# Sign-quantised causal attention, layer normalisation, and capacity-limited routed expert feed-forward layer

A Trainium2 kernel in raw Bass, and a series of changes to it. Each change is traced through the code, then its result is given.

The kernel first runs attention over 4 batches of 4 token groups: signs of `x` are transposed into `q_t`, scaled into `k_t`, and `scores` and `values` accumulate in PSUM while the scalar and vector engines form sigmoid weights as high and low parts. Groups are then normalised, routed by a small matmul, and scattered by indirect DMA into a DRAM buffer of expert slots. A second phase walks the 32 experts, with gate, up and down matmuls and a second normalisation. Five engine streams run in parallel, three of them over a PSUM tensor of 8 banks, where in the attention phase banks 0 to 3 hold scores and `M0` and `M1` (6 and 7) hold transposes. All ordering between engines and DMA queues comes from explicit semaphores whose counts grow over the whole run.

## The inputs

The reference program's inputs, by name, type and shape:

~~~text
L0_attn_x: float32 [4, 2048, 256]
L0_attn_bv_q: float32 [256]
L0_attn_bv_k: float32 [256]
L0_attn_bv_v: float32 [256]
L0_ffn_w_router: float32 [256, 32]
L0_ffn_w_gate: float32 [32, 256, 256]
L0_ffn_w_up: float32 [32, 256, 256]
L0_ffn_w_down: float32 [32, 256, 256]
~~~

## The kernel

This version passes the check below. Parts that the changes do not touch are left out, as marked.

~~~python
from contextlib import ExitStack
import numpy as np
import concourse.bass as bass
from concourse import mybir
ALU = mybir.AluOpType
ACT = mybir.ActivationFunctionType
AX_X = mybir.AxisListType.X
F32 = mybir.dt.float32
F32R = mybir.dt.float32r
BF16 = mybir.dt.bfloat16
U32 = mybir.dt.uint32
P = 128
EPS = 1e-5
MASKED = -30000.0
SKIP = 65536.0
NOBODY = 1 << 20
GT = 4
GQ = GT * P
WRING = 5
SB = 4
PV = SB
SUM = {0: (4, 4), 1: (13, 13), 2: (23, 24), 3: (40, 40)}
STATS = {3: 1, 0: 6, 1: 17, 2: 25}
NORM = {3: (6, 6, 7, 7), 0: (10, 11, 11, 11), 1: (21, 22, 23, 23), 2: (30, 31, 31, 32)}
TURN = {3: 5, 0: 11, 1: 20, 2: 29}
COPY = {3: 9, 0: 14, 1: 23, 2: 33}
ROUTE = {3: 6, 0: 12, 1: 24, 2: 30}
LCOPY = {3: 9, 0: 16, 1: 28, 2: 34}
LTURN = {3: 6, 0: 13, 1: 26, 2: 31}
PICK = {3: 9, 0: 16, 1: 29, 2: 33}
COUNT = {3: 8, 0: 17, 1: 28, 2: 34}
EXPS = {3: 14, 0: 18, 1: 31, 2: 35}
PLACE = {3: 11, 0: 20, 1: 30, 2: 38}
GATE = {3: (14, 15), 0: (18, 19), 1: (30, 30), 2: (37, 39)}
AHEAD = (0, 1)
SIGN = {2: 0, 3: 17, 0: 25, 1: 37}
PREP = {2: 6, 3: 17, 0: 35, 1: 36}
QUERY = {2: 7, 3: 20, 0: 26, 1: 39}
KEY = {1: (1, 3), 2: (8, 10), 3: (24, 24), 0: (31, 33)}
VHIGH = {2: 13, 3: 26, 0: 34, 1: 39}
def kernel_body(nc, x, bv_q, bv_k, bv_v, w_router, w_gate, w_up, w_down, out):
    B, T, D = x.shape
    E, _, F = w_gate.shape
    NT = B * T // P
    NG = T // GQ
    DC, FC = D // P, F // P
    N_TOK = B * T
    CAP = -(-5 * N_TOK // (4 * E))
    ROW = D + 2
    CT = -(-CAP // P)
    CFULL = CAP // P
    CREST = CAP - CFULL * P
    SLOTS = E * CAP
    ZR = 2
    assert NG == 4 and DC == 2 and FC == 2 and NT == 64 and CREST > 0 and E == 32
    STEPS = [(g, j) for g in range(NG) for j in range(GT * g + GT)]
    OFF = [0, 4, 12, 24]
    NS = len(STEPS)
    END = [OFF[g] + GT * g + GT for g in range(NG)]
    U = 4
    assert (E - 4) % U == 0
    out_rows = out.rearrange("b t d -> (b t) d")
    buf = nc.dram_tensor("expert_rows", [SLOTS, ROW], F32)
    buf_rows = buf.ap()
    with ExitStack() as ctx:
        def sb(name, shape, dt):
            return ctx.enter_context(nc.sbuf_tensor(name, shape, dt))
        def sem(name):
            return ctx.enter_context(nc.semaphore(name))
        ps = ctx.enter_context(nc.psum_tensor("ps", [P, 8, 512], F32))
# ... lines 71 to 112 left out
        UR = 2 * U
        raw = xall[:, 0:6 * UR, :].rearrange("p (s k) f -> p s k f", k=6)
        WK = 5
        w_h, w_l = (v_hl[:, n, 0:WK * 3, :].rearrange("p (s k) f -> p s k f", s=3) for n in range(2))
        r_flat = hl_ring[:, :, :, :].rearrange("p a r t -> p (a r t)")
        XN = DC * 2 * CAP
        x_h, x_l = (r_flat[:, n * 2 * XN:(n + 1) * 2 * XN].rearrange("p (s k t) -> p s k t", s=2, t=2 * CAP)
                    for n in range(2))
        HN = FC * CAP
# ... lines 122 to 127 left out
        RO = CT * ROW
# ... lines 129 to 138 left out
        NIDS = 2 * U
# ... lines 140 to 214 left out
        hl_ready = sem("hl_ready")
        h_ready = sem("h_ready")
        gu_done = sem("gu_done")
        y_done = sem("y_done")
        z_step = sem("z_step")
        zst_step = sem("zst_step")
        zmv_clear = sem("zmv_clear")
        zmv_ready = sem("zmv_ready")
        zr_step = sem("zr_step")
        zrs_ready = sem("zrs_ready")
        zq_step = sem("zq_step")
        root_ready = sem("root_ready")
        os_first = sem("os_first")
        ids_in = [sem(f"ids_in{i}") for i in range(NIDS)]
        os_ready = sem("os_ready")
        os_out = [sem(f"os_out{i}") for i in range(3)]
        def atleast(eng, s, value, settle=False):
            if isinstance(value, int) and value <= 0:
                return
            if settle and not isinstance(value, int):
                value = eng.to_reg(value)
                eng.wait_ge(consts, 11)
            eng.wait_ge(s, value)
        block = ctx.enter_context(nc.Block(no_gpsimd_drain=True))
        M0, M1 = 6, 7
        RN = 8
        logits = ps[:, M0, 0:GT * E].rearrange("p (i e) -> p i e", e=E)
        own_pos, over = (ps[:, M0, (GT + n) * E:(GT + n) * E + GT] for n in range(2))
        def x1_by_act(G, tiles):
            return G * GT + (min(tiles, GT // 2) if isinstance(G, int) and G == B * NG - 1 else tiles)
        def tiles_of(e):
            return range(CFULL + e % 2)
        def tiles_to(e):
            return (2 * CFULL + 1) * (e // 2) + CFULL * (e % 2)
        def stored(e):
            return 16 * sum(len(tiles_of(o)) for o in range(e % 3, e + 1, 3))
        def turned_cols(e):
            return (e % 2) * CAP, (e % 2) * CAP + CAP
        def sums(e, t):
            if e == E - 1 and t == 1:
                return ps[:, 0, 0:D]
            return ps[:, 6 + t // 2, (t % 2) * D:(t % 2 + 1) * D]
        def rest_cols(e):
            return (0, CREST) if e % 2 else (CFULL * P, CAP)
        def own_cols(e):
            return (CREST, CAP) if e % 2 else (0, CFULL * P)
        def cols(k):
            g, j = STEPS[k]
            return g, j, max(0, j - GT * g) * P
        @block.sync
        def _(sp):
            def load_x(b, q):
                src = x[b, q * GQ:(q + 1) * GQ, :].rearrange("(i p) d -> p i d", p=P)
                sp.dma_start(xall[:, bass.ds(b * (T // P) + GT * q, GT), :], src).then_inc(x_in[q], 16)
            for h, landed in enumerate((x_half, x_in[0])):
                src = x[0, h * GQ // 2:(h + 1) * GQ // 2, :].rearrange("(i p) d -> p i d", p=P)
                sp.dma_start(xall[:, h * GT // 2:(h + 1) * GT // 2, :], src).then_inc(landed, 16)
            load_x(0, 1)
            sp.dma_start(w_r[:, :, :], w_router.rearrange("(c p) e -> p c e", p=P)).then_inc(w_r_in, 16)
            for q in range(2, NG):
                load_x(0, q)
            sp.wait_ge(zero_step, 3)
            zrows = buf_rows.rearrange("(n p r) w -> n p (r w)", p=P, r=ZR)
            for n in range(SLOTS // (P * ZR)):
                sp.dma_start(zrows[n], zero).then_inc(zero_out, 16)
            def store_alone(G, par):
                atleast(sp, alone_ready, G + 1)
                dst = out_rows[bass.ds(G * GQ, GQ), :].rearrange("(i p) d -> p i d", p=P)
                sp.dma_start(dst, alone[:, par, :, :]).then_inc(alone_out[par], 16)
            def turn_signs(b, q):
                sp.wait_ge(sgn_ready, b * NG + q + 1)
                sp.wait_ge(scores_ready, (b - 1) * NS + min(NS, OFF[3] + GT * q + GT))
                sp.dma_start(q_t[:, q, :, :].rearrange("p c (i t) -> p (c i) t", t=P),
                             sgn[:, :, :, :].rearrange("p c i d -> p (c i d)"), transpose=True).then_inc(qt_in, 16)
            def next_x(b, q):
                sp.wait_ge(v_ready, (b - 1) * NG + q + 1)
                sp.wait_ge(sgn_ready, (b - 1) * NG + q + 1)
                load_x(b, q)
            for b in range(1, B):
                G = (b - 1) * NG
# ... lines 295 to 308 left out
            def load_raw(e):
                for n, w in enumerate((w_gate, w_up, w_down)):
                    sp.dma_start(raw[:, e % UR, 2 * n:2 * n + 2, :],
                                 w[e].rearrange("(c p) f -> p c f", p=P)).then_inc(raw_in[e % UR], 16)
            turn_signs(B - 1, 2)
            store_alone((B - 1) * NG - 1, (NG - 1) % 2)
            for e in range(U):
                sp.wait_ge(res_ready, 6 * (e + 1))
                load_raw(e)
            turn_signs(B - 1, 3)
            def load_xs(e):
                rows = buf_rows[e * CAP:e * CAP + CFULL * P, :]
                sp.dma_start(xs[:, e % U, 0:CFULL, :], rows.rearrange("(i p) w -> p i w", p=P))\
                    .then_inc(xs_in[e % U], 16)
# ... lines 323 to 332 left out
            def load_rest(m):
                for h in range(2):
                    e = 2 * m + h
                    sp.dma_start(xs[h * CREST:(h + 1) * CREST, m % U, CFULL, :],
                                 buf_rows[e * CAP + CFULL * P:(e + 1) * CAP, :]).then_inc(rest_in[m % U], 16)
# ... lines 338 to 373 left out
        def _(pool):
# ... lines 375 to 400 left out
            def values_signed(b, q):
                atleast(pool, x_in[q], (b + 1) * 16, settle=True)
                atleast(pool, v_ready, b * NG + q, settle=True)
                g_.tensor_tensor(v_f32, xall[:, bass.ds(b * (T // P) + GT * q, GT), :],
                                 bv_row[:, :].unsqueeze(1).broadcast_to([P, GT, D]), ALU.mult).then_inc(vs_ready, 1)
            def values_low(b, q):
                sl = slice(GT * q, GT * q + GT)
                atleast(pool, vh_ready, b * NG + q + 1, settle=True)
                g_.tensor_tensor(v_hl[:, 1, sl, :], v_f32, v_hl[:, 0, sl, :].bitcast(F32), ALU.subtract)\
                    .then_inc(v_ready, 1)
# ... lines 411 to 429 left out
            def rows_alone(G, half, par):
                atleast(pool, rstd_step, G * RN + RN, settle=True)
                atleast(pool, x1_ready, x1_by_act(G, GT), settle=True)
                atleast(pool, alone_out[par], half * 16, settle=True)
                g_.tensor_tensor(alone[:, par, :, :], xrow[:, par, :, 0:D],
                                 small[:, 5, :].unsqueeze(2).broadcast_to([P, GT, D]), ALU.mult)\
                    .then_inc(alone_ready, 1)
            def token_numbers(G, par):
                g_.tensor_copy(xrow[:, par, :, D + 1].bitcast(U32), tok[:, :]).then_inc(tok_step, 1)
                atleast(pool, tok_step, G * 2 + 1, settle=True)
                g_.tensor_scalar(tok[:, :], tok[:, :], float(GQ), None, ALU.add).then_inc(tok_step, 1)
                atleast(pool, tok_step, G * 2 + 2, settle=True)
            def scatter(G, par):
                atleast(pool, gate_ready, G + 1, settle=True)
                atleast(pool, slot_ready, G + 1, settle=True)
                for i in range(GT):
                    g_.indirect_dma_start(
                        out=buf_rows, out_offset=bass.IndirectOffsetOnAxis(ap=slot[:, par, i:i + 1], axis=0),
                        in_=xrow[:, par, i, :], in_offset=None, bounds_check=SLOTS - 1,
                        oob_is_err=False).then_inc(scattered[par], 16)
            def batch(b, first, last):
                n = b * NG
                if not first:
                    rstd(n - 1, 1)
                    values_low(b, 1)
                    rows_alone(n - 1, 2 * b - 1, 1)
                    token_numbers(n - 1, 1)
                rstd(n, 0)
                values_signed(b, 2)
                values_low(b, 2)
                rows_alone(n, 2 * b, 0)
                token_numbers(n, 0)
                if not first:
                    scatter(n - 1, 1)
                rstd(n + 1, 1)
                values_signed(b, 3)
                if first:
                    pool.wait_ge(zero_out, 16 * (SLOTS // (P * ZR)))
                rows_alone(n + 1, 2 * b, 1)
                token_numbers(n + 1, 1)
                scatter(n, 0)
                rstd(n + 2, 0)
                values_low(b, 3)
                if not last:
                    values_signed(b + 1, 0)
                rows_alone(n + 2, 2 * b + 1, 0)
                token_numbers(n + 2, 0)
                scatter(n + 1, 1)
                if not last:
                    values_low(b + 1, 0)
                    pool.wait_ge(gate_step, 3 * (n + 2) + 2)
                    values_signed(b + 1, 1)
                if not last:
                    scatter(n + 2, 0)
            pool.wait_ge(consts, 11)
            pool.wait_ge(bv_row_ready, 1)
            pool.wait_ge(x_half, 16)
            g_.tensor_tensor(v_f32[:, 0:1, :], xall[:, 0:1, :], bv_row[:, :].unsqueeze(1), ALU.mult)\
                .then_inc(vs_first, 1)
            pool.wait_ge(key_first, 1)
            pool.wait_ge(x_in[0], 16)
            g_.tensor_tensor(v_f32[:, 1:GT, :], xall[:, 1:GT, :],
                             bv_row[:, :].unsqueeze(1).broadcast_to([P, GT - 1, D]), ALU.mult).then_inc(vs_ready, 1)
            pool.wait_ge(v_first, 1)
            pool.wait_ge(v_ready, 1)
            values_signed(0, 1)
            values_low(0, 1)
            batch(0, True, False)
            for b in range(1, B - 1):
                batch(b, False, False)
            batch(B - 1, False, True)
            last = (B - 1) * NG
            def second_rstd(R, n):
                e, p = R * U + n, n % 2
                ct, q = CFULL + p, e % 3
                pool.wait_ge(zmv_ready, tiles_to(e + 1))
                g_.tensor_scalar(zrs[:, q, 0, 0:ct], zmv[:, q, 0:ct, 1], EPS / 4, None, ALU.add).then_inc(zr_step, 1)
                g_.tensor_tensor(zrs[:, q, 3, 0:ct], zmv[:, q, 0:ct, 0], mone[:, 0:ct], ALU.mult).then_inc(zr_step, 1)
                pool.wait_ge(zr_step, 3 * e + 2)
# ... lines 509 to 511 left out
                g_.tensor_tensor(zrs[:, q, 2, 0:ct], zrs[:, q, 3, 0:ct], zrs[:, q, 1, 0:ct], ALU.mult)\
                    .then_inc(zrs_ready, 1)
            def store(R, n, tiles):
                e, p = R * U + n, n % 2
                pool.wait_ge(ids_in[e % NIDS], 16 * (1 + 2 * p) * (e // NIDS + 1))
# ... lines 517 to 534 left out
            def turn(R, n):
                if n >= 3:
                    store(R, n - 3, range(1))
                if n >= 2:
                    second_rstd(R, n - 2)
                if n >= 3:
                    store(R, n - 3, tiles_of(n - 3)[1:])
# ... lines 542 to 549 left out
            RL = (E - 4) // U
            turn(RL, 3)
            store(RL, 1, range(1))
            second_rstd(RL, 2)
            store(RL, 1, tiles_of(1)[1:])
            store(RL, 2, tiles_of(2))
            store(RL, 3, tiles_of(3))
            for o in range(E - 3, E):
                pool.wait_ge(os_out[o % 3], stored(o))
        @block.scalar
        def _(act):
            s_ = nc.scalar
            for n, v in enumerate((bv_q, bv_k)):
                act.dma_start(bvec[:, n, :], v.rearrange("(c p) -> p c", p=P),
                              allow_slow_non_contiguous=True).then_inc(bvec_in, 16)
            act.dma_start(bv_row[:, :], bv_v.partition_broadcast(P)).then_inc(bv_row_in, 16)
            act.wait_ge(consts, 11)
            s_.activation(spare[:, :], spare[:, :], ACT.Sigmoid).then_inc(table_ready, 1)
            def signs(b, q):
                act.wait_ge(x_in[q], (b + 1) * 16)
                if b > 0:
                    atleast(act, qt_in, 16 * ((b - 1) * NG + q))
                atleast(act, sgn_turned, min(b * NG + q, NG))
                s_.activation(sgn[:, :, :, :].rearrange("p c i d -> p i c d"),
                              xall[:, bass.ds(b * (T // P) + GT * q, GT), :].rearrange("p i (c d) -> p i c d", d=P),
                              ACT.Sign)\
                    .then_inc(sgn_ready, 1)
            def values_high(b, q):
                act.wait_ge(vs_ready, b * NG + q + 1)
                atleast(act, pv_done, (b - 1) * NS + OFF[3] + GT * q + GT)
                s_.activation(v_hl[:, 0, GT * q:GT * q + GT, :], v_f32, ACT.Copy).then_inc(vh_ready, 1)
            def weights(b, k):
                g, j, lo = cols(k)
                n = b * NS + k
                act.wait_ge(scores_ready, n + 1)
                atleast(act, pv_done, n - WRING + 1)
                s_.activation(hl_ring[:, 0, k % WRING, lo:GQ], ps[:, k % SB, lo:GQ], ACT.Sigmoid, scale=0.25)\
                    .then_inc(ah_ready, 1)
                s_.activation(ps[:, k % SB, lo:GQ], ps[:, k % SB, lo:GQ], ACT.Sigmoid, scale=0.25)\
                    .then_inc(a_ready, 1)
            def normalise(G, turn, par, tiles=range(GT)):
                act.wait_ge(rstd_step, G * RN + 4)
                atleast(act, scattered[par], turn * 16 * GT)
                for i in tiles:
                    s_.activation(xrow[:, par, i, 0:D], res[par][:, i, :], ACT.Identity,
                                  bias=small[:, 7, i:i + 1], scale=small[:, 1, i:i + 1]).then_inc(x1_ready, 1)
            def copy_x1t(G, chunks=range(DC)):
                act.wait_ge(x1_turned, G + 1)
                atleast(act, lgt_done, G)
                for c in chunks:
                    s_.activation(x1_t[:, c, :], ps[:, M0 + c, :], ACT.Copy).then_inc(x1t_ready, 1)
            def copy_lgt(G):
                act.wait_ge(lgt_done, G + 1)
                atleast(act, logits_done, G)
                s_.activation(lg_t[:, :], ps[:, M0, 0:P], ACT.Copy).then_inc(lgt_ready, 1)
            def gates(G):
                act.wait_ge(below_ready, G + 1)
                atleast(act, gate_ready, G)
                s_.activation(sg[:, 0, :, :], below[:, :, :], ACT.Sigmoid).then_inc(sg_ready, 1)
                s_.activation(sg[:, 1, :, :], below[:, :, :], ACT.Sigmoid, scale=-1.0).then_inc(sg_ready, 1)
            def high_weights(R, n):
                e, s, p = R * U + n, (R * U + n) % UR, n % 2
                act.wait_ge(raw_in[s], 48 * (e // UR + 1))
                atleast(act, y_done, tiles_to(e - 2) if e > 2 else 0)
                atleast(act, wl_ready, e - 2)
                s_.activation(w_h[:, e % 3, :, :], raw[:, s, 0:WK, :], ACT.Copy).then_inc(wh_ready, 1)
            def batch(b, first, last):
                for k in range(NS):
                    weights(b, k)
                    for g in (3, 0, 1, 2):
                        if g == 3 and first:
                            continue
                        bb = b - 1 if g == 3 else b
                        turn = 2 * b + {3: -1, 0: 0, 1: 0, 2: 1}[g]
                        for i in range(GT):
                            if k == NORM[g][i]:
                                normalise(bb * NG + g, turn, g % 2, range(i, i + 1))
                        if k == COPY[g]:
                            copy_x1t(bb * NG + g)
                        if k == LCOPY[g]:
                            copy_lgt(bb * NG + g)
                        if k == EXPS[g]:
                            gates(bb * NG + g)
                    if first and k == 0:
                        signs(0, 1)
                    if first and k == 5:
                        values_high(0, 1)
                    for q in range(NG):
                        if q in AHEAD and last:
                            continue
                        bb = b + 1 if q in AHEAD else b
                        if k == (max(SIGN[q], 4) if first else SIGN[q]):
                            signs(bb, q)
                        if k == VHIGH[q]:
                            values_high(bb, q)
                    if last and k in (NS - 4, NS - 2):
                        act.wait_ge(pv_done, (B - 1) * NS + OFF[3] + 2 * WK)
                        high_weights(0, (k - NS + 4) // 2)
            for tiles, landed, done in ((slice(0, GT // 2), x_half, sgn_half), (slice(GT // 2, GT), x_in[0], sgn_ready)):
                act.wait_ge(landed, 16)
                s_.activation(sgn[:, :, tiles, :].rearrange("p c i d -> p i c d"),
                              xall[:, tiles, :].rearrange("p i (c d) -> p i c d", d=P), ACT.Sign).then_inc(done, 1)
            turned = ps[:, M0, :].bitcast(BF16)[:, 0:GQ]
            act.wait_ge(sgn_turned, 1)
            s_.activation(q_t[:, 0, 0, :], turned, ACT.Copy).then_inc(q_first, 1)
            act.wait_ge(qksgn_ready, 1)
            s_.activation(k_t[:, 0, 0:GQ], turned, ACT.Copy, scale=qk_sgn[:, 0:1]).then_inc(kt_ready, 1)
            act.wait_ge(vs_first, 1)
            s_.activation(v_hl[:, 0, 0:1, :], v_f32[:, 0:1, :], ACT.Copy).then_inc(vh_first, 1)
            batch(0, True, False)
            for b in range(1, B - 1):
                batch(b, False, False)
            batch(B - 1, False, True)
            act.wait_ge(table_ready, 1)
            s_.activation(spare[:, :], spare[:, :], ACT.Exp).then_inc(table_ready, 1)
            normalise(B * NG - 1, 2 * B - 1, 1, range(GT // 2))
            copy_x1t(B * NG - 1, range(1))
            copy_lgt(B * NG - 1)
            act.wait_ge(below_ready, B * NG)
            act.wait_ge(gate_ready, B * NG - 1)
            s_.activation(quot[:, :, :], below[:, :, :], ACT.Exp).then_inc(exp_ready, 1)
            act.wait_ge(table_ready, 2)
            s_.activation(spare[:, :], spare[:, :], ACT.Silu).then_inc(table_ready, 1)
            for par in range(2):
                act.wait_ge(scattered[par], 16 * GT * B * NG // 2)
# ... lines 675 to 687 left out
            def silu(R, n, f):
                e = R * U + n
                act.wait_ge(gu_done, FC * e + f + 1)
                atleast(act, hp_ready if f == 0 else h_ready, e)
                s_.activation(act_s[:, f, :], ps[:, 2 + 2 * f, 0:CAP], ACT.Silu).then_inc(silu_ready, 1)
            def high_hidden(R, n):
                e, p = R * U + n, n % 2
                lo, hi = own_cols(e)
                act.wait_ge(hp_ready, e + 1)
                atleast(act, y_done, tiles_to(e - 1) if e > 1 else 0)
                s_.activation(act_q[:, e % U, :], ps[:, 3, slice(*rest_cols(e))], ACT.Copy).then_inc(hr_ready, 1)
                s_.activation(act_r[:, p, 0, :], ps[:, 3, lo:hi], ACT.Copy).then_inc(hh_ready, 1)
            def second_norm(R, n):
                e, p = R * U + n, n % 2
                act.wait_ge(zrs_ready, e + 1)
                q = e % 3
                if e >= 3:
                    act.wait_ge(os_out[q], stored(e - 3))
                for t in tiles_of(e)[e == E - 1:]:
                    s_.activation(o_s[q][:, t, :], z[:, q, t, :], ACT.Identity,
                                  bias=zrs[:, q, 2, t:t + 1], scale=zrs[:, q, 1, t:t + 1]).then_inc(os_ready, 1)
            def turn(R, n, ahead=True):
                if ahead and n >= 1:
# ... lines 711 to 718 left out
            act.wait_ge(xs_turned, 1)
            s_.activation(x_h[:, 0, 0, 0:CT * P], ps[:, 0, 0:CT * P], ACT.Copy).then_inc(xh_ready, 1)
            turn(0, 0)
            turn(0, 1)
# ... lines 723 to 727 left out
            RL = (E - 4) // U
            turn(RL, 2)
            turn(RL, 3, ahead=False)
            act.wait_ge(table_ready, 3)
            s_.activation(spare[:, :], spare[:, :], ACT.Sqrt).then_inc(table_ready, 1)
            second_norm(RL, 2)
            act.wait_ge(zmv_ready, tiles_to(E))
            s_.activation(zq[:, 1, :], zmv[:, (E - 1) % 3, :, 1], ACT.Sqrt, bias=eps4[:, 0:1]).then_inc(root_ready, 1)
            second_norm(RL, 3)
        @block.tensor
        def _(pe):
            mm = nc.tensor.matmul
            def keep_warm(n, bank=0, moving=q_t[:, 0, 0, :]):
                for _ in range(n):
                    mm(ps[:, bank, 0:moving.shape[-1]], onesb[:, :], moving, start=True, stop=True)
            def scores(b, k):
                g, j, lo = cols(k)
                n = b * NS + k
                if j == 0:
                    if b == 0:
                        pe.wait_ge(qt_ready, g + 1)
                    else:
                        pe.wait_ge(qt_in, 16 * ((b - 1) * NG + g + 1))
                if j == GT * g:
                    if n == 0:
                        pe.wait_ge(q_first, 1)
                        pe.wait_ge(key_first, 1)
                    pe.wait_ge(kt_ready, DC * (b * NG + g + 1) - 1)
                atleast(pe, al_ready, n - SB + 1)
                o = ps[:, k % SB, lo:GQ]
                diag = j >= GT * g
                for c in range(DC):
                    last = mm(o, k_t[:, c, j * P:(j + 1) * P], q_t[:, g, c, lo:GQ],
                              start=(c == 0), stop=(c == DC - 1 and not diag))
                if diag:
                    last = mm(ps[:, k % SB, lo:lo + P], identb[:, :], maskb[:, :], start=False, stop=True)
                last.then_inc(scores_ready, 1)
            def values(b, k):
# ... lines 766 to 783 left out
                last.then_inc(pv_done, 1)
            def turn_signs(b, q):
                n = b * NG + q
                pe.wait_ge(sgn_ready, n + 1)
                o = ps[:, M1, :].bitcast(BF16).rearrange("p (c t) -> p c t", c=DC)
                for c in range(DC):
                    for i in range(GT):
                        last = nc.tensor.transpose(o[:, c, i * P:(i + 1) * P], sgn[:, c, i, :],
                                                   identb[:, :])
                last.then_inc(sgn_turned, 1)
            def turn_x1(G, par):
                for i in range(GT):
                    pe.wait_ge(x1_ready, G * GT + i + 1)
                    for c in range(DC):
                        last = nc.tensor.transpose(ps[:, M0 + c, i * P:(i + 1) * P],
                                                   xrow[:, par, i, c * P:(c + 1) * P], ident[:, :])
                last.then_inc(x1_turned, 1)
# ... lines 801 to 812 left out
            def turn_logits(G):
                pe.wait_ge(lgt_ready, G + 1)
                nc.tensor.transpose(ps[:, M0, 0:GT * E], lg_t[:, :], ident[:, :]).then_inc(logits_done, 1)
            def counts(G):
                pe.wait_ge(hot_ready, G + 1)
# ... lines 818 to 826 left out
            def batch(b, first, last):
                for k in range(NS):
                    if first and k < 2:
                        values(0, k)
                        if k == 0:
                            turn_signs(0, 1)
                        else:
                            scores(0, SB)
                            scores(0, SB + 1)
                    else:
                        if k + SB < NS:
                            scores(b, k + SB)
                        elif not last:
                            scores(b + 1, k + SB - NS)
                        values(b, k)
                    for g in (3, 0, 1, 2):
                        if g == 3 and first:
                            continue
                        G = (b - 1 if g == 3 else b) * NG + g
                        if k == TURN[g]:
                            prepared = NG if b > 0 else 2 + sum(PREP[q] < k for q in (2, 3))
                            atleast(pe, slot_ready, G)
                            pe.wait_ge(qt_ready, prepared)
                            turn_x1(G, g % 2)
                        if k == ROUTE[g]:
                            router(G)
                        if k == LTURN[g]:
                            turn_logits(G)
                        if k == COUNT[g]:
                            counts(G)
                    for q in range(NG):
                        if first and k == PREP[q] and q not in AHEAD:
                            pe.wait_ge(qt_ready, q)
                            turn_signs(0, q)
            pe.wait_ge(consts, 11)
            keep_warm(12, moving=identb[:, :])
            pe.wait_ge(sgn_half, 1)
            for i in range(GT):
                if i == GT // 2:
                    pe.wait_ge(sgn_ready, 1)
                for c in range(DC):
                    turned = nc.tensor.transpose(ps[:, M0 + c, :].bitcast(BF16)[:, i * P:(i + 1) * P], sgn[:, c, i, :], identb[:, :])
            turned.then_inc(sgn_turned, 1)
            keep_warm(12, moving=identb[:, :])
            for k in range(SB):
                scores(0, k)
            keep_warm(5, bank=M0)
            batch(0, True, False)
            for b in range(1, B - 1):
                batch(b, False, False)
            batch(B - 1, False, True)
            G = B * NG - 1
            pe.wait_ge(al_ready, B * NS)
            keep_warm(22)
            pe.wait_ge(slot_ready, G)
            for c in range(DC):
                for i in (2, 0, 3, 1):
# ... lines 884 to 887 left out
                    turned = nc.tensor.transpose(ps[:, M0 + c, i * P:(i + 1) * P],
                                                 xrow[:, 1, i, c * P:(c + 1) * P], ident[:, :])
                turned.then_inc(x1_turned, 1)
            router(G)
            turn_logits(G)
# ... lines 893 to 964 left out
            def turn(R, n, ahead=True):
                gate_up(R, n, 0)
                if ahead:
                    turn_x(R, n + 1)
                if n >= 1:
                    down(R, n - 1)
                gate_up(R, n, 1)
# ... lines 972 to 976 left out
            turn(0, 0)
            turn(0, 1)
            for R in range((E - 4) // U):
                for n in range(2, 2 + U):
                    turn(R, n)
            RL = (E - 4) // U
            turn(RL, 2)
            turn(RL, 3, ahead=False)
            down(RL, 3)
        @block.vector
        def _(dve):
            v_ = nc.vector
            dve.wait_ge(bvec_in, 32)
            v_.tensor_scalar(bneg[:, :, :], bvec[:, :, :], 0.0, None, ALU.is_lt).then_inc(bias_step, 1)
            dve.wait_ge(bias_step, 1)
            v_.scalar_tensor_tensor(out=bsgn[:, :, :], in0=bvec[:, :, :], scalar=0.0, in1=bneg[:, :, :],
                                    op0=ALU.is_gt, op1=ALU.subtract).then_inc(bsgn_ready, 1)
            dve.wait_ge(bv_row_in, 16)
            v_.tensor_scalar(bv_neg[:, :], bv_row[:, :], 0.0, None, ALU.is_lt).then_inc(bias_step, 1)
            dve.wait_ge(bias_step, 2)
            v_.scalar_tensor_tensor(out=bv_row[:, :], in0=bv_row[:, :], scalar=0.0, in1=bv_neg[:, :],
                                    op0=ALU.is_gt, op1=ALU.subtract).then_inc(bv_row_ready, 1)
            dve.wait_ge(bsgn_ready, 1)
            v_.tensor_tensor(qk_sgn[:, :], bsgn[:, 0, :], bsgn[:, 1, :], ALU.mult).then_inc(qksgn_ready, 1)
            v_.memset(hot[:, 0, GT, :], 0.0).then_inc(seen_ready, 1)
            dve.wait_ge(qksgn_ready, 1)
            dve.wait_ge(consts, 11)
            def queries(b, q):
                n = b * NG + q
                dve.wait_ge(sgn_turned, n + 1)
                o = ps[:, M1, :].bitcast(BF16).rearrange("p (c t) -> p c t", c=DC)
                v_.tensor_copy(q_t[:, q, :, :], o).then_inc(qt_ready, 1)
            def keys(b, q, c):
                if b == 0:
                    dve.wait_ge(qt_ready, q + 1)
                else:
                    dve.wait_ge(qt_in, 16 * ((b - 1) * NG + q + 1))
                v_.tensor_scalar(k_t[:, c, q * GQ:(q + 1) * GQ], q_t[:, q, c, :], qk_sgn[:, c:c + 1], None, ALU.mult)\
                    .then_inc(kt_ready, 1)
            def low(b, k):
                g, j, lo = cols(k)
# ... lines 1018 to 1022 left out
                v_.tensor_tensor(hl_ring[:, 1, r, lo:GQ], ps[:, k % SB, lo:GQ],
                                 hl_ring[:, 0, r, lo:GQ].bitcast(F32), ALU.subtract).then_inc(al_ready, 1)
            def residual(G, i, done, par):
                dve.wait_ge(pv_done, done)
                atleast(dve, x1_ready, (G - 1) * GT)
                v_.tensor_tensor(res[par][:, i:i + 2, :], ps[:, PV + i // 2, :].rearrange("p (i d) -> p i d", d=D),
                                 xall[:, bass.ds(G * GT + i, 2), :], ALU.add).then_inc(res_ready, 2)
            def row_statistics(G, i, par):
                dve.wait_ge(res_ready, G * GT + i + 2)
                for t in (i, i + 1):
                    v_.bn_stats(stats[:, par, t, :], res[par][:, t, :]).then_inc(stats_step, 1)
            def statistics(G, par):
                row_statistics(G, GT - 2, par)
                dve.wait_ge(stats_step, (G + 1) * GT)
                atleast(dve, rstd_step, G * RN, settle=True)
                for i in range(GT):
                    v_.bn_aggr(mv[:, i, :], stats[:, par, i, :]).then_inc(mv_ready, 1)
            SN = 7
            def pick(G, part):
                base = G * SN
                if part == 0:
# ... lines 1044 to 1047 left out
                    v_.tensor_tensor(below[:, :, :], logits, top[:, :].unsqueeze(2).broadcast_to([P, GT, E]),
                                     ALU.subtract).then_inc(below_ready, 1)
                    return
                dve.wait_ge(below_ready, G + 1)
# ... lines 1052 to 1089 left out
            def place_and_gate(G, par):
# ... lines 1091 to 1097 left out
                dve.wait_ge(gate_step, 3 * G + 1)
                v_.tensor_scalar(rt[:, 1, :], rt[:, 1, :], 2.0, None, ALU.mult).then_inc(gate_step, 1)
                dve.wait_ge(route_step, base + 1)
                v_.tensor_scalar(over, own_pos, CAP + 0.5, SKIP, ALU.is_gt, ALU.mult).then_inc(route_step, 1)
                v_.scalar_tensor_tensor(out=rt[:, 0, :], in0=topd[:, :], scalar=-float(CAP), in1=own_pos,
                                        op0=ALU.mult, op1=ALU.add).then_inc(route_step, 1)
# ... lines 1104 to 1108 left out
            def low_weights(R, n):
                e, s, p = R * U + n, (R * U + n) % UR, n % 2
                dve.wait_ge(wh_ready, e + 1)
                v_.tensor_tensor(w_l[:, e % 3, :, :], raw[:, s, 0:WK, :], w_h[:, e % 3, :, :].bitcast(F32),
                                 ALU.subtract).then_inc(wl_ready, 1)
            def add_pair(b, g, i):
                residual(b * NG + g, i, b * NS + END[g] - GT + i + 2, g % 2)
                if i > 0:
                    row_statistics(b * NG + g, i - 2, g % 2)
            def batch(b, first, last):
                for k in range(NS):
                    low(b, k)
                    if first and k == 0:
                        dve.wait_ge(vh_ready, 1)
                        v_.tensor_tensor(v_hl[:, 1, 1:GT, :], v_f32[:, 1:GT, :], v_hl[:, 0, 1:GT, :].bitcast(F32),
                                         ALU.subtract).then_inc(v_ready, 1)
                    if first and k == 2:
                        queries(0, 1)
                    for g in range(NG):
                        for i in (0, 2):
                            if k == SUM[g][i // 2]:
                                add_pair(b, g, i)
                            if k + NS == SUM[g][i // 2] and not first:
                                add_pair(b - 1, g, i)
                    for g in (3, 0, 1, 2):
                        if g == 3 and first:
                            continue
                        G = (b - 1 if g == 3 else b) * NG + g
                        if k == STATS[g]:
                            statistics(G, g % 2)
                        if k in (PICK[g], PICK[g] + 1):
                            pick(G, k - PICK[g])
                        late = last and g == NG - 2
                        if k == PLACE[g] and not late:
                            place(G, g % 2)
                        for part in range(2):
                            if k == GATE[g][part] and not (late and part == 1):
                                gate(G, g % 2, part)
                    for q in range(NG):
                        if first and k == QUERY[q] and q not in AHEAD:
                            queries(0, q)
                        for c in range(DC):
                            if k == (max(KEY[q][c], 3) if first else KEY[q][c]) and not (q == 0 and last):
                                keys(b + 1 if q == 0 else b, q, c)
            turned = ps[:, M1, :].bitcast(BF16)[:, 0:GQ]
            dve.wait_ge(sgn_turned, 1)
            v_.tensor_copy(q_t[:, 0, 1, :], turned).then_inc(qt_ready, 1)
            v_.tensor_scalar(k_t[:, 1, 0:GQ], turned, qk_sgn[:, 1:2], None, ALU.mult).then_inc(key_first, 1)
            dve.wait_ge(vh_first, 1)
            v_.tensor_tensor(v_hl[:, 1, 0:1, :], v_f32[:, 0:1, :], v_hl[:, 0, 0:1, :].bitcast(F32), ALU.subtract)\
                .then_inc(v_first, 1)
            dve.wait_ge(vs_ready, 1)
            v_.tensor_copy(v_hl[:, 0, 1:GT, :], v_f32[:, 1:GT, :]).then_inc(vh_ready, 1)
            batch(0, True, False)
            for b in range(1, B - 1):
                batch(b, False, False)
            batch(B - 1, False, True)
            G = B * NG - 1
            residual(G, 0, B * NS - GT + 2, 1)
            row_statistics(G, 0, 1)
# ... lines 1169 to 1173 left out
            for i in range(GT // 2, GT):
                v_.tensor_scalar(xrow[:, 1, i, 0:D], res[1][:, i, :], mv[:, i, 0:1], small[:, 1, i:i + 1],
                                 ALU.subtract, ALU.mult).then_inc(x1_late, 1)
            gate(G - 1, 0, 1)
            dve.wait_ge(x1_turned, G + 2)
            dve.wait_ge(logits_done, G)
            v_.tensor_copy(x1_t[:, 1, :], ps[:, M0 + 1, :]).then_inc(x1t_late, 1)
            pick(G, 0)
            pick(G, 1)
# ... lines 1183 to 1188 left out
            def low_x(R, n):
                e, p = R * U + n, n % 2
                dve.wait_ge(xh_ready, e + 1)
                atleast(dve, gu_done, FC * (e - 2))
                w = CFULL * P + P if p == 0 else CFULL * P
                lo = 0 if p == 0 else 2 * CAP - w
                v_.tensor_tensor(x_l[:, e // 2 % 2, :, lo:lo + w], ps[:, 0:DC, 0:w],
                                 x_h[:, e // 2 % 2, :, lo:lo + w].bitcast(F32), ALU.subtract).then_inc(xl_ready, 1)
            def hidden(R, n, f):
                e, p = R * U + n, n % 2
# ... lines 1199 to 1205 left out
            def low_hidden(R, n):
                e, p = R * U + n, n % 2
                lo, hi = own_cols(e)
                dve.wait_ge(hh_ready, e + 1)
                v_.tensor_tensor(act_r[:, p, 1, :], ps[:, 3, lo:hi], act_r[:, p, 0, :].bitcast(F32),
                                 ALU.subtract).then_inc(hl_ready, 1)
            def z_statistics(e, t):
                dve.wait_ge(z_step, tiles_to(e) + t + 1)
                v_.bn_stats(zst[:, t, :], z[:, e % 3, t, :]).then_inc(zst_step, 1)
# ... lines 1215 to 1262 left out
            RL = (E - 4) // U
# ... lines 1264 to 1285 left out
_INS = ["L0_attn_x", "L0_attn_bv_q", "L0_attn_bv_k", "L0_attn_bv_v", "L0_ffn_w_router", "L0_ffn_w_gate",
        "L0_ffn_w_up", "L0_ffn_w_down"]
_OUTS = [((4, 2048, 256), "float32")]
def kernel(**inputs):
# ... lines 1290 to 1295 left out
    for name in _INS:
        a = _np.ascontiguousarray(inputs[name])
        arrays[f"in_{name}_dram"] = a
        args.append(nc.dram_tensor(f"in_{name}_dram", a.shape, _mybir.dt.from_np(a.dtype), kind="ExternalInput").ap())
    for i, (shape, dtype) in enumerate(_OUTS):
        dt = _mybir.dt.from_np(_np.dtype(dtype))
        args.append(nc.dram_tensor(f"out_{i}_dram", shape, dt, kind="ExternalOutput").ap())
# ... lines 1303 to 1307 left out
~~~

## The check

Each version is built for the chip and then run in the instruction-level simulator with its race detector on. The run must end, and the outputs must be finite and agree with the reference within bounds. A version can fail by a data race (a PSUM bank conflict among them), a semaphore race, a deadlock, NaN or inf, wrong values, a read of memory that it has not written, or a refusal by the build. The simulator fills memory that was never written with NaN and refuses most reads of bytes that still belong to an earlier tile.

## Change 1, to the kernel above

~~~diff
--- before.py
+++ after.py
@@ -649,11 +649,11 @@
                 act.wait_ge(landed, 16)
                 s_.activation(sgn[:, :, tiles, :].rearrange("p c i d -> p i c d"),
                               xall[:, tiles, :].rearrange("p i (c d) -> p i c d", d=P), ACT.Sign).then_inc(done, 1)
-            turned = ps[:, M0, :].bitcast(BF16)[:, 0:GQ]
+            turned = ps[:, M1, :].bitcast(BF16).rearrange("p (c t) -> p c t", c=DC)
             act.wait_ge(sgn_turned, 1)
-            s_.activation(q_t[:, 0, 0, :], turned, ACT.Copy).then_inc(q_first, 1)
+            s_.activation(q_t[:, 0, 0, :], turned[:, 0, :], ACT.Copy).then_inc(q_first, 1)
             act.wait_ge(qksgn_ready, 1)
-            s_.activation(k_t[:, 0, 0:GQ], turned, ACT.Copy, scale=qk_sgn[:, 0:1]).then_inc(kt_ready, 1)
+            s_.activation(k_t[:, 0, 0:GQ], turned[:, 0, :], ACT.Copy, scale=qk_sgn[:, 0:1]).then_inc(kt_ready, 1)
             act.wait_ge(vs_first, 1)
             s_.activation(v_hl[:, 0, 0:1, :], v_f32[:, 0:1, :], ACT.Copy).then_inc(vh_first, 1)
             batch(0, True, False)
@@ -860,12 +860,13 @@
                             turn_signs(0, q)
             pe.wait_ge(consts, 11)
             keep_warm(12, moving=identb[:, :])
+            o = ps[:, M1, :].bitcast(BF16).rearrange("p (c t) -> p c t", c=DC)
             pe.wait_ge(sgn_half, 1)
             for i in range(GT):
                 if i == GT // 2:
                     pe.wait_ge(sgn_ready, 1)
                 for c in range(DC):
-                    turned = nc.tensor.transpose(ps[:, M0 + c, :].bitcast(BF16)[:, i * P:(i + 1) * P], sgn[:, c, i, :], identb[:, :])
+                    turned = nc.tensor.transpose(o[:, c, i * P:(i + 1) * P], sgn[:, c, i, :], identb[:, :])
             turned.then_inc(sgn_turned, 1)
             keep_warm(12, moving=identb[:, :])
             for k in range(SB):
@@ -1150,10 +1151,10 @@
                         for c in range(DC):
                             if k == (max(KEY[q][c], 3) if first else KEY[q][c]) and not (q == 0 and last):
                                 keys(b + 1 if q == 0 else b, q, c)
-            turned = ps[:, M1, :].bitcast(BF16)[:, 0:GQ]
+            turned = ps[:, M1, :].bitcast(BF16).rearrange("p (c t) -> p c t", c=DC)
             dve.wait_ge(sgn_turned, 1)
-            v_.tensor_copy(q_t[:, 0, 1, :], turned).then_inc(qt_ready, 1)
-            v_.tensor_scalar(k_t[:, 1, 0:GQ], turned, qk_sgn[:, 1:2], None, ALU.mult).then_inc(key_first, 1)
+            v_.tensor_copy(q_t[:, 0, 1, :], turned[:, 1, :]).then_inc(qt_ready, 1)
+            v_.tensor_scalar(k_t[:, 1, 0:GQ], turned[:, 1, :], qk_sgn[:, 1:2], None, ALU.mult).then_inc(key_first, 1)
             dve.wait_ge(vh_first, 1)
             v_.tensor_tensor(v_hl[:, 1, 0:1, :], v_f32[:, 0:1, :], v_hl[:, 0, 0:1, :].bitcast(F32), ALU.subtract)\
                 .then_inc(v_first, 1)
~~~

The first sign transposes now put both chunks in the two halves of bank `M1`, instead of one chunk each in `M0` and `M1`, and both readers follow. Two things are to be checked: whether the scalar and vector engines' reads of the halves of `M1` may overlap in time, and whether `turn_signs(0, 1)` rewrites `M1` only after all those reads.

`M1` has 2 KiB per partition, so `turned` has two halves of 512 BF16 columns. The scalar engine reads `turned[:, 0, :]` twice, for `q_t[:, 0, 0, :]` after `act.wait_ge(sgn_turned, 1)` and for `k_t[:, 0, 0:GQ]` after `act.wait_ge(qksgn_ready, 1)`. The vector engine reads `turned[:, 1, :]` twice after `dve.wait_ge(sgn_turned, 1)`. `qksgn_ready` is given by the vector engine before either of its reads, and before them that engine waits on neither `q_first` nor `kt_ready`. Both engines are released by the same increment, with nothing between their reads. The PSUM page of the Trainium skill says that two engines on one bank and quadrant collide, reads against reads and disjoint columns included, so separate halves give no protection.

For the rewrite, `scores(0, 0)` waits for `qt_ready`, `q_first`, `key_first` and `kt_ready` at 1, one for each of the four reads. `turn_signs(0, 1)` comes after it, in `batch(0, True, False)`. That place holds; the unordered reads of `M1` are the race.

Verdict: it fails with a data race.

Result: the version failed with a data race.

~~~text
PsumBankConflict: PSUM bank conflict (core 0): DVE READ(ps) and the earlier Activation READ(ps) both use PSUM bank 7, partitions 0-31, and nothing orders them: the earlier instruction is Activation instruction #8 and engine DVE is only synchronized with Activation instructions through #6. Two engines may not access one 2048-byte PSUM bank within the same 32-partition quadrant at the same time, reads included and whether or not their bytes overlap (here partitions 0-127 on Activation and 0-127 on DVE): the bank is one single-ported RAM per partition and the hardware does not arbitrate. On trn2 the NEFF runs to completion and NRT reports TRAINIUM_NC_ERROR_TYPE_PSUM_COLLISION (NRT_EXEC_COMPLETED_WITH_ERR, code 1004), a colliding read can return corrupted data and a colliding Activation or DVE write is mostly dropped; measured for every pairing of a PE write, an Activation read or write and a DVE read or write in one block, clean across quadrants and across banks. Order the two with a semaphore wait, or put them on different banks. (neuron-cc's scheduler fences such pairs, in a pass concourse does not run; Tile serializes the accesses to each PSUM bank.)
[cut]
~~~

## Change 2, to the kernel above

~~~diff
--- before.py
+++ after.py
@@ -266,9 +266,11 @@
             def load_x(b, q):
                 src = x[b, q * GQ:(q + 1) * GQ, :].rearrange("(i p) d -> p i d", p=P)
                 sp.dma_start(xall[:, bass.ds(b * (T // P) + GT * q, GT), :], src).then_inc(x_in[q], 16)
-            for h, landed in enumerate((x_half, x_in[0])):
-                src = x[0, h * GQ // 2:(h + 1) * GQ // 2, :].rearrange("(i p) d -> p i d", p=P)
-                sp.dma_start(xall[:, h * GT // 2:(h + 1) * GT // 2, :], src).then_inc(landed, 16)
+            load_x(0, 0)
+            sp.dma_start(bv_row[:, :], bv_v.partition_broadcast(P)).then_inc(bv_row_in, 16)
+            for n, v in enumerate((bv_q, bv_k)):
+                sp.dma_start(bvec[:, n, :], v.rearrange("(c p) -> p c", p=P),
+                             allow_slow_non_contiguous=True).then_inc(bvec_in, 16)
             load_x(0, 1)
             sp.dma_start(w_r[:, :, :], w_router.rearrange("(c p) e -> p c e", p=P)).then_inc(w_r_in, 16)
             for q in range(2, NG):
~~~

The first block of `x` is loaded by one `load_x(0, 0)` in place of two half loads, and the sync queue also loads `bv_row` and `bvec`. Two things are to be checked: whether `bv_row` and `bvec` are each written only before their readers and the in-place sign step start, and whether every wait on `x_half` still has a matching increment.

The sync queue now issues one DMA into `bv_row` and two into `bvec`, with no wait before them. The scalar block still opens with its own two DMAs into `bvec` and one into `bv_row`, also with no wait. Each destination therefore has two writers on two queues: `bvec_in` will reach 64 against `dve.wait_ge(bvec_in, 32)`, and `bv_row_in` will reach 32 against a wait for 16. The DMA page of the Trainium skill leaves only a waited completion semaphore to order one DMA after another, and neither queue waits for the other. The writes of `bvec[:, 0, :]` are unordered, and a late copy into `bv_row` can replace the signs that the vector engine has written in place.

The increment of `x_half` stood in the removed loop, while the scalar block and `pool.wait_ge(x_half, 16)` still wait for 16. Those waits would park the engines. The duplicate bias loads come sooner: they stand at the head of both queues, ahead of any wait, so a race between them is met before those waits.

Verdict: it fails with a data race.

Result: the version failed with a data race.

~~~text
RaceCondition: Single-core race (core 0)
WRITE(bvec) without proper synchronization with prior op WRITE(bvec) that updates bvec_in to 16, but this WRITE only waited on bvec_in >= 0. Both are SDMA packets (numbered per (queue, engine) ring, over the whole run, in the order their producers registered them): prior is packets on HWDGE queue of Activation (qActDynamicHW) engines 0,1,2,3,4,5,6,7,8,9,10,11,12,13,14,15 (#0 on engine 0); current is packets on HWDGE queue of SP (qSPDynamicHW) engines 0,1,2,3,4,5,6,7,8,9,10,11,12,13,14,15 (#2 on engine 0): different DMA queues, and nothing but a waited semaphore orders packets across queues. Re [cut]
[cut]
~~~

## Change 3, to the kernel above

~~~diff
--- before.py
+++ after.py
@@ -750,7 +750,6 @@
                         pe.wait_ge(qt_in, 16 * ((b - 1) * NG + g + 1))
                 if j == GT * g:
                     if n == 0:
-                        pe.wait_ge(q_first, 1)
                         pe.wait_ge(key_first, 1)
                     pe.wait_ge(kt_ready, DC * (b * NG + g + 1) - 1)
                 atleast(pe, al_ready, n - SB + 1)
~~~

The tensor engine no longer waits on `q_first` before the first call of `scores`. Two things are to be checked: whether the remaining wait on `kt_ready` implies that the scalar engine's write of `q_t[:, 0, 0, :]` has completed, and whether `qt_ready` and `key_first` cover the chunk 1 parts of `q_t` and `k_t` that the same matmuls read.

The scalar engine issues the copy into `q_t[:, 0, 0, :]` and then the activation into `k_t[:, 0, 0:GQ]`, which carries `.then_inc(kt_ready, 1)`. For `n == 0` the remaining wait, `DC * (b * NG + g + 1) - 1`, asks for 2 * 1 - 1 = 1. The `keys` calls cannot supply that 1: `keys(0, 1, c)` needs `qt_ready` at 2, hence `turn_signs(0, 1)`, which the tensor engine issues after these scores. The Trainium skill's PSUM page states that the scalar queue is strict FIFO and that engine-attached increments fire on completion, so `kt_ready` at 1 stands behind the `q_t` copy too. `keep_warm(5, bank=M0)`, which overwrites the source of both, follows the same wait.

The matmuls read `q_t[:, g, c, lo:GQ]` and `k_t[:, c, j * P:(j + 1) * P]` for `c` 0 and 1. `pe.wait_ge(qt_ready, g + 1)` asks for 1, given by the vector copy into `q_t[:, 0, 1, :]`; `key_first` is given by the write of `k_t[:, 1, 0:GQ]`. All four pieces are covered, and `q_first` merely has no waiter.

Verdict: it passes the check.

Result: the version passed the check.

## Change 4, to the kernel above

~~~diff
--- before.py
+++ after.py
@@ -483,7 +483,7 @@
                     scatter(n + 2, 0)
             pool.wait_ge(consts, 11)
             pool.wait_ge(bv_row_ready, 1)
-            pool.wait_ge(x_half, 16)
+            pool.wait_ge(x_in[0], 16)
             g_.tensor_tensor(v_f32[:, 0:1, :], xall[:, 0:1, :], bv_row[:, :].unsqueeze(1), ALU.mult)\
                 .then_inc(vs_first, 1)
             pool.wait_ge(key_first, 1)
~~~

The pool engine's first product, on tile 0 of `xall`, now waits on `x_in[0]` instead of `x_half`. Two things are to be checked: whether `x_in[0]` reaching 16 implies that the DMA which writes `xall[:, 0:1, :]` has landed, and whether the later product over `xall[:, 1:GT, :]` is ordered after both half loads.

The two half loads are issued in order on the sync queue, the first adding 16 to `x_half`, the second 16 to `x_in[0]`. Tile 0 belongs to the first. Both have 128 partitions as the slowest dimension of source and destination, and by the DMA page of the Trainium skill 128 gives k = 16, so each load runs on all 16 engines. The same page says that an engine's semaphore increment lands only after every earlier write from that engine. All 16 increments of the second load therefore stand behind the first load's writes on the same 16 engines, and `x_in[0]` at 16 covers `xall[:, 0:1, :]`. With fewer engines in the later load this would not follow.

The later product reads tile 1 from the first half and tiles 2 and 3 from the second. It keeps its own `pool.wait_ge(x_in[0], 16)`. It also follows `key_first`, which needs `sgn_turned`, which needs `sgn_half` and `sgn_ready`, and the scalar engine gave those after `x_half` and `x_in[0]` reached 16. Neither load waits on the pool engine, so no circle arises.

Verdict: it passes the check.

Result: the version passed the check.

## Change 5, on top of change 3

~~~diff
--- before.py
+++ after.py
@@ -224,6 +224,8 @@
         zrs_ready = sem("zrs_ready")
         zq_step = sem("zq_step")
         root_ready = sem("root_ready")
+        zeps_ready = sem("zeps_ready")
+        zpow_ready = sem("zpow_ready")
         os_first = sem("os_first")
         ids_in = [sem(f"ids_in{i}") for i in range(NIDS)]
         os_ready = sem("os_ready")
@@ -266,9 +268,11 @@
             def load_x(b, q):
                 src = x[b, q * GQ:(q + 1) * GQ, :].rearrange("(i p) d -> p i d", p=P)
                 sp.dma_start(xall[:, bass.ds(b * (T // P) + GT * q, GT), :], src).then_inc(x_in[q], 16)
-            for h, landed in enumerate((x_half, x_in[0])):
-                src = x[0, h * GQ // 2:(h + 1) * GQ // 2, :].rearrange("(i p) d -> p i d", p=P)
-                sp.dma_start(xall[:, h * GT // 2:(h + 1) * GT // 2, :], src).then_inc(landed, 16)
+            load_x(0, 0)
+            sp.dma_start(bv_row[:, :], bv_v.partition_broadcast(P)).then_inc(bv_row_in, 16)
+            for n, v in enumerate((bv_q, bv_k)):
+                sp.dma_start(bvec[:, n, :], v.rearrange("(c p) -> p c", p=P),
+                             allow_slow_non_contiguous=True).then_inc(bvec_in, 16)
             load_x(0, 1)
             sp.dma_start(w_r[:, :, :], w_router.rearrange("(c p) e -> p c e", p=P)).then_inc(w_r_in, 16)
             for q in range(2, NG):
@@ -483,11 +487,10 @@
                     scatter(n + 2, 0)
             pool.wait_ge(consts, 11)
             pool.wait_ge(bv_row_ready, 1)
-            pool.wait_ge(x_half, 16)
+            pool.wait_ge(x_in[0], 16)
             g_.tensor_tensor(v_f32[:, 0:1, :], xall[:, 0:1, :], bv_row[:, :].unsqueeze(1), ALU.mult)\
                 .then_inc(vs_first, 1)
             pool.wait_ge(key_first, 1)
-            pool.wait_ge(x_in[0], 16)
             g_.tensor_tensor(v_f32[:, 1:GT, :], xall[:, 1:GT, :],
                              bv_row[:, :].unsqueeze(1).broadcast_to([P, GT - 1, D]), ALU.mult).then_inc(vs_ready, 1)
             pool.wait_ge(v_first, 1)
@@ -559,10 +562,6 @@
         @block.scalar
         def _(act):
             s_ = nc.scalar
-            for n, v in enumerate((bv_q, bv_k)):
-                act.dma_start(bvec[:, n, :], v.rearrange("(c p) -> p c", p=P),
-                              allow_slow_non_contiguous=True).then_inc(bvec_in, 16)
-            act.dma_start(bv_row[:, :], bv_v.partition_broadcast(P)).then_inc(bv_row_in, 16)
             act.wait_ge(consts, 11)
             s_.activation(spare[:, :], spare[:, :], ACT.Sigmoid).then_inc(table_ready, 1)
             def signs(b, q):
@@ -645,15 +644,14 @@
                     if last and k in (NS - 4, NS - 2):
                         act.wait_ge(pv_done, (B - 1) * NS + OFF[3] + 2 * WK)
                         high_weights(0, (k - NS + 4) // 2)
-            for tiles, landed, done in ((slice(0, GT // 2), x_half, sgn_half), (slice(GT // 2, GT), x_in[0], sgn_ready)):
-                act.wait_ge(landed, 16)
-                s_.activation(sgn[:, :, tiles, :].rearrange("p c i d -> p i c d"),
-                              xall[:, tiles, :].rearrange("p i (c d) -> p i c d", d=P), ACT.Sign).then_inc(done, 1)
-            turned = ps[:, M0, :].bitcast(BF16)[:, 0:GQ]
-            act.wait_ge(sgn_turned, 1)
-            s_.activation(q_t[:, 0, 0, :], turned, ACT.Copy).then_inc(q_first, 1)
+            signs(0, 0)
+            act.wait_ge(bvec_in, 32)
+            s_.activation(bsgn[:, :, :], bvec[:, :, :], ACT.Sign).then_inc(bsgn_ready, 1)
+            act.wait_ge(bv_row_in, 16)
+            s_.activation(bv_row[:, :], bv_row[:, :], ACT.Sign).then_inc(bv_row_ready, 1)
             act.wait_ge(qksgn_ready, 1)
-            s_.activation(k_t[:, 0, 0:GQ], turned, ACT.Copy, scale=qk_sgn[:, 0:1]).then_inc(kt_ready, 1)
+            act.wait_ge(qt_ready, 1)
+            s_.activation(k_t[:, 0, 0:GQ], q_t[:, 0, 0, :], ACT.Copy, scale=qk_sgn[:, 0:1]).then_inc(kt_ready, 1)
             act.wait_ge(vs_first, 1)
             s_.activation(v_hl[:, 0, 0:1, :], v_f32[:, 0:1, :], ACT.Copy).then_inc(vh_first, 1)
             batch(0, True, False)
@@ -858,14 +856,8 @@
                             pe.wait_ge(qt_ready, q)
                             turn_signs(0, q)
             pe.wait_ge(consts, 11)
-            keep_warm(12, moving=identb[:, :])
-            pe.wait_ge(sgn_half, 1)
-            for i in range(GT):
-                if i == GT // 2:
-                    pe.wait_ge(sgn_ready, 1)
-                for c in range(DC):
-                    turned = nc.tensor.transpose(ps[:, M0 + c, :].bitcast(BF16)[:, i * P:(i + 1) * P], sgn[:, c, i, :], identb[:, :])
-            turned.then_inc(sgn_turned, 1)
+            keep_warm(28, moving=identb[:, :])
+            turn_signs(0, 0)
             keep_warm(12, moving=identb[:, :])
             for k in range(SB):
                 scores(0, k)
@@ -985,16 +977,6 @@
         @block.vector
         def _(dve):
             v_ = nc.vector
-            dve.wait_ge(bvec_in, 32)
-            v_.tensor_scalar(bneg[:, :, :], bvec[:, :, :], 0.0, None, ALU.is_lt).then_inc(bias_step, 1)
-            dve.wait_ge(bias_step, 1)
-            v_.scalar_tensor_tensor(out=bsgn[:, :, :], in0=bvec[:, :, :], scalar=0.0, in1=bneg[:, :, :],
-                                    op0=ALU.is_gt, op1=ALU.subtract).then_inc(bsgn_ready, 1)
-            dve.wait_ge(bv_row_in, 16)
-            v_.tensor_scalar(bv_neg[:, :], bv_row[:, :], 0.0, None, ALU.is_lt).then_inc(bias_step, 1)
-            dve.wait_ge(bias_step, 2)
-            v_.scalar_tensor_tensor(out=bv_row[:, :], in0=bv_row[:, :], scalar=0.0, in1=bv_neg[:, :],
-                                    op0=ALU.is_gt, op1=ALU.subtract).then_inc(bv_row_ready, 1)
             dve.wait_ge(bsgn_ready, 1)
             v_.tensor_tensor(qk_sgn[:, :], bsgn[:, 0, :], bsgn[:, 1, :], ALU.mult).then_inc(qksgn_ready, 1)
             v_.memset(hot[:, 0, GT, :], 0.0).then_inc(seen_ready, 1)
@@ -1149,10 +1131,9 @@
                         for c in range(DC):
                             if k == (max(KEY[q][c], 3) if first else KEY[q][c]) and not (q == 0 and last):
                                 keys(b + 1 if q == 0 else b, q, c)
-            turned = ps[:, M1, :].bitcast(BF16)[:, 0:GQ]
-            dve.wait_ge(sgn_turned, 1)
-            v_.tensor_copy(q_t[:, 0, 1, :], turned).then_inc(qt_ready, 1)
-            v_.tensor_scalar(k_t[:, 1, 0:GQ], turned, qk_sgn[:, 1:2], None, ALU.mult).then_inc(key_first, 1)
+            queries(0, 0)
+            dve.wait_ge(qt_ready, 1)
+            v_.tensor_scalar(k_t[:, 1, 0:GQ], q_t[:, 0, 1, :], qk_sgn[:, 1:2], None, ALU.mult).then_inc(key_first, 1)
             dve.wait_ge(vh_first, 1)
             v_.tensor_tensor(v_hl[:, 1, 0:1, :], v_f32[:, 0:1, :], v_hl[:, 0, 0:1, :].bitcast(F32), ALU.subtract)\
                 .then_inc(v_first, 1)
~~~

The start is reworked: one load of the first `x` block, bias loads on the sync queue, bias signs by `ACT.Sign`, and first signs through `turn_signs(0, 0)` and `queries(0, 0)`. Two things are to be checked: whether the waits on `bsgn_ready`, `qksgn_ready`, `qt_ready` and `key_first` form no cycle, and whether `scores` reads `q_t[:, 0]` only after `queries(0, 0)` writes both chunks.

`signs(0, 0)` waits only for `x_in[0]` at 16, since its `sgn_turned` count is 0. The scalar engine then gives `bsgn_ready` after `bvec_in` reaches 32 and `bv_row_ready` after `bv_row_in` reaches 16, both fed by the sync queue, now the only loader. The vector engine turns `bsgn_ready` into `qksgn_ready`, then `queries(0, 0)` waits for `sgn_turned`, which `turn_signs(0, 0)` gives after `sgn_ready`. `qt_ready` at 1 frees the vector write behind `key_first` and the scalar write behind `kt_ready`. The pool's `vs_first` needs only `consts`, `bv_row_ready` and `x_in[0]`, and `vs_ready` also `key_first`. Every arrow points forward, so no circle exists.

`queries` copies `q_t[:, q, :, :]`, both chunks, in one instruction that carries the first increment of `qt_ready`. `scores` for group 0 waits for `qt_ready` at 1, then `key_first` for `k_t` chunk 1 and `kt_ready` at 2 * 1 - 1 = 1 for chunk 0. The version it starts from already has no wait on `q_first`. These first signs in `M1` are read by that copy alone, so the later `turn_signs(0, 1)` follows their reader.

Verdict: it passes the check.

Result: the version passed the check.
